# A change to a kernel

A Trainium2 kernel in raw Bass. Each change is traced through the code before it is run; then its result is given, and at the end why.

## The inputs

From the reference program:

~~~python
kernel_name = 'mk_gnn_resnorm_d4_gnn_r16_31a1ea'
~~~

The reference program's inputs, by name, type and shape:

~~~text
x: float32 [3125, 64]
src: int32 [103125]
dst: int32 [103125]
edge_attr_16: float32 [103125, 16]
edge_type_16: int32 [103125]
edge_type_4: int32 [103125]
edge_weight1: float32 [103125, 1]
L0_gnn_We: float32 [16, 64]
L0_gnn_be: float32 [64]
L0_gnn_W1: float32 [64, 64]
L0_gnn_b1: float32 [64]
L0_gnn_W2: float32 [64, 64]
L0_gnn_b2: float32 [64]
L1_gnn_We1: float32 [64, 128]
L1_gnn_as_e1: float32 [8, 16]
L1_gnn_ad_e1: float32 [8, 16]
L1_gnn_b_e1: float32 [128]
L1_gnn_bn1_g: float32 [128]
L1_gnn_bn1_b: float32 [128]
L1_gnn_We2: float32 [128, 256]
L1_gnn_as_e2: float32 [8, 32]
L1_gnn_ad_e2: float32 [8, 32]
L1_gnn_b_e2: float32 [32]
L1_gnn_Wd1: float32 [32, 128]
L1_gnn_as_d1: float32 [8, 16]
L1_gnn_ad_d1: float32 [8, 16]
L1_gnn_b_d1: float32 [128]
L1_gnn_bn2_g: float32 [128]
L1_gnn_bn2_b: float32 [128]
L1_gnn_Wd2: float32 [128, 512]
L1_gnn_as_d2: float32 [8, 64]
L1_gnn_ad_d2: float32 [8, 64]
L1_gnn_b_d2: float32 [64]
L2_gnn_W: float32 [4, 64, 64]
L2_gnn_b: float32 [4, 64]
L2_gnn_w_ih: float32 [192, 64]
L2_gnn_w_hh: float32 [192, 64]
L2_gnn_b_ih: float32 [192]
L2_gnn_b_hh: float32 [192]
L3_gnn_weight: float32 [16, 64, 64]
~~~

## The kernel

This version passes the check below. Parts that the changes do not touch are left out, as marked.

~~~python
from contextlib import ExitStack
import concourse.bass as bass
from concourse import mybir
ALU = mybir.AluOpType
ACT = mybir.ActivationFunctionType
AX = mybir.AxisListType.X
F32 = mybir.dt.float32
I32 = mybir.dt.int32
BF16 = mybir.dt.bfloat16
N, E, D = 3125, 103125, 64
NB = 25
NP = NB * 128
ACW = NP + 128
NS = 31
NS2 = 28
HALF = 50
NT = 806
NTP = 812
SP, SL = 116, 896
K = 13
NG = NT // K
BIG = 1.0e30
CHP = [(c, min(512, NP - c)) for c in range(0, NP, 512)]
CHUNKS = [(0, 4), (4, 4), (8, 4), (12, 1)]
NC_ = len(CHUNKS)
SW = 128 * NS
KG = 16
GR = [(c, min(KG, NT - c)) for c in range(0, NT, KG)]
NGR = len(GR)
SPL = 4064
class Sig:
    def __init__(self, sem, step=1):
        self.sem, self.step, self.sent, self.taken = sem, step, 0, 0
    def one(self):
        self.sent += self.step
        return self.sem, self.step
    def now(self):
        return self.sem, self.sent
    def next(self):
        self.taken += self.step
        return self.sem, self.taken
def build(nc, I, out):
    with ExitStack() as ctx:
        ctx.enter_context(nc.allow_non_contiguous_dma(reason="bias columns"))
        v, a, t, g, s = nc.vector, nc.scalar, nc.tensor, nc.gpsimd, nc.sync
        def sb(name, shape, dt=F32):
            return ctx.enter_context(nc.sbuf_tensor(name, shape, dt))
        def sig(name):
            return Sig(ctx.enter_context(nc.semaphore(name)))
        def dsig(name):
            return Sig(ctx.enter_context(nc.semaphore(name)), 16)
        def dram(name, shape, dt=F32):
            return nc.dram_tensor(name, shape, dt).ap()
        ps = [ctx.enter_context(nc.psum_tensor(f"ps{i}", [128, 512], F32)) for i in range(8)]
        V, A, T = sig("dve_done"), sig("act_done"), sig("pe_done")
        t2v, t2a, a2v = sig("pe_for_dve"), sig("pe_for_act"), sig("act_for_dve")
        const = sig("pool_consts")
        ident = sb("ident", [128, 128])
        iota = sb("iota", [128, 128])
        ones = sb("ones", [1, 128])
        srcT = sb("srcT_s", [128, NT], I32)
        dstT = sb("dstT_s", [128, NT], I32)
        rel = sb("rel", [128, NT])
        ns = sb("ns", [SP, SL])
        dst0 = sb("dst0", [128, 7], I32)
        start = sb("start", [128, NB], I32)
        xn = sb("xn", [128, NB, D])
        pool = sb("pool", [128, NP + 1600 + 18716])
        xT = pool[:, 0:NP]
        wl = pool[:, NP:NP + 1600]
        arena = pool[:, NP + 1600:NP + 1600 + 18716]
        ACC = sb("ACC", [128, 5 * SPL])
        acc4 = ACC[:, 0:4 * ACW].rearrange("p (i n) -> p i n", i=4)
        acc = acc4[:, 0, :]
        wsT = sb("wsT", [128, NTP])
        sdn = sb("sdn", [128, NB, 8])
        gates = acc4[:, 1, 0:1536]
# ... lines 78 to 84 stand in the diff
        onec = sb("onec", [128, 1])
        cfl = sb("cfl", [SP, 2])
        aux = sb("aux", [128, 2 * SP])
        frow = aux[0:8, :].rearrange("p (a q) -> p a q", a=2)
        node = sb("node", [128, NB], I32)
        relS = small[:, 208:240]
        winS = aux[0:1, 100:132].bitcast(I32)
        rel2, pidx, win2 = pool[:, 21830:21830 + NS2], pool[:, 21860:21861], pool[0:1, 21870:21870 + NS2].bitcast(I32)
        first2, low = aux[:, 0:NB].bitcast(I32), aux[:, NB:2 * NB].bitcast(I32)
        fpair = aux[:, 50:100].rearrange("p (b k) -> p b k", k=2)
        ne = arena[0:SP, 9000:9000 + SL]
        dstS = arena[0:SP, 0:SL + 2].bitcast(I32)
        srcS = arena[0:SP, 4000:4000 + SL].bitcast(I32)
        brow = arena[0:1, 2000:2000 + NT]
        cb = arena[0:SP, 3000:3016]
        ws = arena[0:SP, 8000:8000 + SL]
        sf, sa_, sb_ = (arena[0:SP, 5000 + SL * j:5000 + SL * (j + 1)] for j in range(3))
        wv = wsT[:, :].rearrange("p (q c) -> p c q", c=7)
        edge_d = dram("edge_d", (128 * NTP, 8))
        cnt_d = dram("cnt_d", (NS2 << 21, 1), BF16)
        cnt4 = cnt_d.rearrange("(b p j c) o -> b p (j c o)", b=NS2, p=128, c=128)
        key_d = dram("key_d", (SP, SL))
        flag_d = dram("flag_d", (4096, 2))
        cidx = arena[:, 17500:17500 + NT].bitcast(I32)
        cmul = arena[:, 10816:10816 + NT]
        cval = arena[:, 18306:18306 + 403].bitcast(BF16)
        keyT = arena[:, 10010:10010 + NT]
        et4 = arena[:, 11622:11622 + NT].bitcast(I32)
        ctmp = arena[:, 12428:12428 + NT].bitcast(I32)
        dlow = arena[:, 15750:15750 + SL].bitcast(I32)
        ctil = arena[:, 13234:13234 + NT].bitcast(I32)
        et4S = arena[0:SP, 14040:14040 + SL].bitcast(I32)
        krow = [ACC[:, ACW * (1 + j):ACW * (1 + j) + 2 * K * 128] for j in range(2)]
        same = [arena[:, 11622 + 256 * j:11622 + 256 * (j + 1)] for j in range(7)]
        zero = arena[:, 14950:15750].bitcast(BF16)
        types_in, key_out = dsig("types_in"), dsig("key_out")
        krow_in = [dsig("krow0_in"), dsig("krow1_in")]
        filled, flag0, flagged, counted = dsig("cnt_filled"), dsig("flag_zeroed"), dsig("flagged"), dsig("counted")
        counted_ready = sig("counts_ready")
        lists, srcs_in, next_in = dsig("lists_in"), dsig("srcS_in"), dsig("next_in")
        srcT_in = dsig("srcT_in")
        seg_d = dram("seg_d", (NGR, 128, 129))
        slot_d = dram("slot_d", (1, 4352))
        zeroed = dsig("edge_d_zeroed")
        mark = {}
        def barrier():
            for e in (v, a, t, g, s):
                for x in (V, A, T):
                    if x.sent:
                        e.wait_ge(*x.now())
                for x in (t2v, t2a, a2v):
                    if x.sent:
                        e.wait_ge(*x.now())
        def rv(x):
            return x[:, ::-1]
        HALVES = ((0, 403), (403, NT))
        def vector_scan(dst, src, back, init):
            v.wait_ge(*V.now())
            if back:
                v.tensor_tensor_scan(out=rv(dst), data0=rv(ne[:, :]), data1=rv(src), initial=init,
                                     op0=ALU.mult, op1=ALU.add).then_inc(*V.one())
            else:
                v.tensor_tensor_scan(out=dst, data0=ns[:, :], data1=src, initial=init,
                                     op0=ALU.mult, op1=ALU.add).then_inc(*V.one())
        def vector_carry(ends, back):
            er, cr = small[0:1, 0:SP], small[0:1, SP:2 * SP]
            res, cmp_ = small[0:SP, 232:233], small[0:SP, 236:237]
            v.wait_ge(*V.now())
            v.tensor_copy(cmp_, ends).then_inc(*V.one())
            mark["ends", back] = V.now()
            v.wait_ge(*t2v.next())
            v.tensor_copy(er, ps[5][0:1, 0:SP]).then_inc(*V.one())
            v.memset(cr[:, SP - 1:SP] if back else cr[:, 0:1], 0.0).then_inc(*V.one())
            v.wait_ge(*V.now())
            if back:
                v.tensor_tensor_scan(out=rv(cr[:, 0:SP - 1]), data0=rv(frow[0:1, 1, 1:SP]), data1=rv(er[:, 1:SP]),
                                     initial=0.0, op0=ALU.mult, op1=ALU.add).then_inc(*V.one())
            else:
                v.tensor_tensor_scan(out=cr[:, 1:SP], data0=frow[0:1, 0, 0:SP - 1], data1=er[:, 0:SP - 1],
                                     initial=0.0, op0=ALU.mult, op1=ALU.add).then_inc(*V.one())
# ... lines 165 to 358 left out
        def sync_prep():
            s.dma_start(srcT[:, :], I["srcT"][:, :]).then_inc(*srcT_in.one())
            s.dma_start(dstT[:, :], I["dstT"][:, :]).then_inc(*lists.one())
            s.dma_start(cst[:, :], I["cst"][:, :]).then_inc(*lists.one())
# ... lines 363 to 593 left out
        gat_w = dsig("gat_w")
        def sync_weights(kin, C, W_in, as_in, ad_in):
            HC = 8 * C
# ... lines 597 to 690 left out
        scale_mm, scaled, turned, turn_out = sig("gat_scale_mm"), sig("gat_scaled"), sig("gat_turned"), sig("gat_turn_out")
        slot_hot, slot_mm, slot_add = sig("gat_slot_hot"), sig("gat_slot_mm"), sig("gat_slot_add")
        A5 = ACC[:, :].rearrange("p (i n) -> p i n", i=5)
        CHS = [(c, min(512, SW - c)) for c in range(0, SW, 512)]
        nsum = pool[:, 16300:16300 + ACW]
        frs, grs, nrow = (ACC[0:1, SPL * j:SPL * (j + 1)] for j in (2, 3, 4))
        QS, CS = 16, SW // 16
# ... lines 698 to 704 left out
        part_in, share_out = dsig("slot_parts_in"), dsig("shares_out")
# ... lines 706 to 711 left out
        def sync_slot_rows(gi):
# ... lines 713 to 718 left out
            elif gi == 18:
                s.wait_ge(*slot_out.now())
                s.dma_start(relS[:, 0:NS], row_d[0, 0:SW].rearrange("(b p) -> p b", p=128)).then_inc(*rel_in.one())
                firsts = row_d[0, 0:SW].rearrange("(b c) -> b c", c=128)[:, 0]
                s.dma_start(first_s, firsts.partition_broadcast(128)).then_inc(*rel_in.one())
                by_seg = slot_d[0, 0:SW].rearrange("(q c) -> q c", q=QS).unsqueeze(0).to_broadcast([8, QS, CS])
                s.dma_start(neg[:, 0:CS], by_seg).then_inc(*neg_in.one())
                ends = slot_d[0, CS:CS + SW].rearrange("(q c) -> q c", q=QS)[:, 0:1].unsqueeze(0).to_broadcast([8, QS, 1])
                s.dma_start(neg[:, CS:CS + 1], ends).then_inc(*neg_in.one())
        def vector_slot_map(gi):
# ... lines 729 to 735 left out
            elif gi == 7:
                v.wait_ge(*V.now())
                v.tensor_copy(winS[:, 0:NS], nrow[:, 0:SW].rearrange("o (b c) -> o b c", c=128)[:, :, 0]).then_inc(*V.one())
# ... lines 739 to 765 left out
        PLANES = {16: (72, 2, 64), 32: (100, 3, 64), 64: (106, 5, 96)}
        BK = (0, 1, 2, 3, 5, 6, 7)
        STORES = ((0, 8), (8, 8), (16, 8), (24, 1))
        def gat(name, kin, C, dst, following, bn):
            HC = 8 * C
            RW = HC + 8
            M, NPL, MX = PLANES[C]
            RS = M * NPL
            mxc = M * (NPL - 1) + MX
            nout = 128 if dst is None else C
            S, R = {16: (4, 3), 32: (2, 3), 64: (2, 2)}[C]
            PIECE = 128 // C
            TURN, BACK, EXP = (7, 15, 11) if C == 64 else (-1, 11, 7)
# ... lines 779 to 792 left out
            layer = "abcd".index(name)
            p0, p1 = EARLY + (BESIDE + MERGED) * layer, NT - BESIDE - MERGED - LATE
            tm0, to0, tq0 = tile_mm.sent, tile_oh.sent, tile_out.sent
            pk0, et0, mx0, lg0, pb0, wr0 = (x.sent for x in (packed, eT, mxT, logit, prob, wready))
            sc_0, sd_0, tn0, to_0, hot0, smm0, sad0 = (
                x.sent for x in (scale_mm, scaled, turned, turn_out, slot_hot, slot_mm, slot_add))
# ... lines 799 to 803 left out
            def sync_table():
                if layer == 0:
# ... lines 806 to 819 left out
            def vector_table():
# ... lines 821 to 840 left out
                v.memset(ACC[:, 0:NPL * SPL], 0.0).then_inc(*V.one())
# ... lines 842 to 891 left out
            RT = 32 if C == 64 else 48
            OHT = 24 if C == 64 else 32
# ... lines 894 to 951 left out
            def vector_edge_weights(gi):
# ... lines 953 to 963 left out
                for c1, m in halves(gi):
                    j = c1 - c
                    for q in range(j, j + m, PIECE):
                        n_ = min(PIECE, j + m - q)
                        gv = rows[:, q:q + n_, 8:RW].rearrange("p k (h c) -> p k h c", h=8)
                        product = v.tensor_tensor(out=gv, in0=gv,
                                                  in1=wk[:, q:q + n_, :].unsqueeze(3).to_broadcast([128, n_, 8, C]),
# ... lines 971 to 979 left out
            def vector_pass():
                vector_edge_prepare(0)
                for gi in range(NGR):
# ... lines 983 to 985 left out
                    if layer == 0:
# ... lines 987 to 993 left out
            def planes(tile):
                st, k = tile // S, tile % S
                if C == 16:
                    return [ps[2 * (st % R) + k // 2][0:M, 256 * (k % 2):256 * (k % 2) + 256]]
                if C == 32:
                    return [ps[2 * (st % R) + k][0:M, 0:384]]
                return [ps[2 * (st % R) + k][0:M, 0:512], ps[4 + st % R][0:M, 128 * k:128 * k + 128]]
            def scalar_slots(tile, reg):
# ... lines 1002 to 1008 left out
                win = A5[0:M, :, tile:SPL]
                pl = planes(tile)
                if C == 64:
# ... lines 1012 to 1014 left out
                else:
                    a.activation(win[:, 0:NPL, bass.ds(reg, 128)], pl[0].rearrange("p (i c) -> p i c", c=128),
# ... lines 1017 to 1037 left out
                r = 8 * n
                t.wait_ge(logit.sem, lg0 + gi + 1)
                t.transpose(mC[:, 0:r], ml[0:r, :], ident[0:r, 0:r])
                t.wait_ge(prob.sem, pb0 + gi + 1)
                t.transpose(pC[:, 0:r], et[0:r, b, :], ident[0:r, 0:r]).then_inc(*mxT.one())
            def tensor_tile(tile):
                if tile % 8 == 0:
                    t.wait_ge(wready.sem, wr0 + half_no[tile] + 1)
                    t.wait_ge(tile_oh.sem, to0 + half_no[tile] + 1)
                if tile % S == 0 and tile >= R * S:
                    t.wait_ge(tile_out.sem, tq0 + set_of(tile) - R)
                pl, oh = planes(tile), ohr[:, tile % OHT, :]
                for i in range(NPL):
                    o = pl[i // 4][:, 128 * (i % 4):128 * (i % 4) + 128]
                    mm = t.matmul(o, gbr[:, tile % RT, M * i:M * i + M], oh, start=True, stop=True)
                if tile % S == S - 1 or tile == NT - 1:
                    mm.then_inc(*tile_mm.one())
            def tensor_pass():
                tensor_turn_scores(0)
                tensor_turn_back(0)
                for gi in range(NGR):
                    c, n = GR[gi]
                    if TURN < 0 and gi + 1 < NGR:
                        tensor_turn_scores(gi + 1)
                    for k in range(n):
                        tensor_tile(c + k)
                        if k == TURN and gi + 1 < NGR:
                            tensor_turn_scores(gi + 1)
                        if k == BACK and gi + 1 < NGR:
                            tensor_turn_back(gi + 1)
            def gpsimd_pass():
                g.wait_ge(*tab.now())
                if layer == 0:
                    g.iota(pair_no, [[1, NT // 2]], base=0, channel_multiplier=0).then_inc(*pair_nos.one())
                for gi in range(NGR):
                    c0, n = GR[gi]
                    for c in range(c0, c0 + n):
                        if c >= RT and c % S == 0:
                            g.wait_ge(tile_mm.sem, tm0 + set_of(c - RT))
                        g.indirect_dma_start(
                            out=gbr[:, c % RT, 0:RW], out_offset=None, in_=ht,
                            in_offset=bass.IndirectOffsetOnAxis(ap=srcT[:, c:c + 1], axis=0)).then_inc(*gat_g[gi % 3].one())
                        if layer == 3:
                            scatter_counts(p0 + (p1 - p0) * c // NT, p0 + (p1 - p0) * (c + 1) // NT)
                g.wait_ge(*tile_out.now())
                s0 = p0 if layer < 3 else p1
                scatter_counts(s0, s0 + BESIDE)
            def gpsimd_merge():
                s0 = (p0 if layer < 3 else p1) + BESIDE
                for b in range(NS):
                    g.wait_ge(slot_mm.sem, smm0 + b + 1)
                    scatter_counts(s0 + b, s0 + b + 1)
                if layer == 3:
                    scatter_counts(s0 + NS, NT)
            def sync_pass():
                s.wait_ge(gat_sc.sem, sc0 + 16 * NB)
                s.wait_ge(*tab.now())
                if layer == 0:
                    for x in fseg_out:
                        s.wait_ge(*x.now())
                for gi in range(0, NGR, 2):
                    b, q, m, c = gi // 2 % 2, gi % 4, min(2, NGR - gi), GR[gi][0]
                    n = sum(GR[gi + i][1] for i in range(m))
                    if gi >= 4:
                        s.wait_ge(logit.sem, lg0 + gi - 2)
                    s.dma_start(seg[:, q:q + m, :], seg_d[gi:gi + m].rearrange("g p c -> p g c")).then_inc(*lists_g[b].one())
                    s.dma_start(sdl[:, q:q + m, :].rearrange("p b f -> p (b f)")[:, 0:8 * n],
                                sdt_d[:, 8 * c:8 * (c + n)]).then_inc(*lists_g[b].one())
                    if layer == 0:
                        sync_slot_rows(gi)
            vector_table()
            scalar_table()
            tensor_table()
            sync_table()
            gpsimd_table()
            vector_pass()
            scalar_pass()
            tensor_pass()
            sync_pass()
            gpsimd_pass()
# ... lines 1118 to 1123 stand in the diff
            wrow = pool[0:1, 1600:2112].rearrange("o (k p) -> o k p", k=4)
            crow = pool[0:1, 2112:2112 + 258].rearrange("o (k p) -> o k p", k=2)
            ps0, em0, cm0, cr0, sh0 = part_in.sent, ends_mm.sent, carry_mm.sent, carried.sent, share_out.sent
            def segments(x):
                return x.rearrange("h (q c) -> h q c", q=QS)
            def sync_slots():
                s.wait_ge(*tile_out.now())
                s.wait_ge(*wready.now())
                s.dma_start(xm, segments(m_)).then_inc(*part_in.one())
                s.dma_start(xw, segments(den)).then_inc(*part_in.one())
                if dst is not None:
                    s.dma_start(small[0:C, 0:1], dst[1].unsqueeze(1)).then_inc(*gat_b.one())
                else:
# ... lines 1137 to 1143 stand in the diff
                v.memset(nsum[:, :], 0.0).then_inc(*V.one())
                v.tensor_scalar(con, neg, 0.0, None, ALU.is_equal).then_inc(*V.one())
                v.tensor_reduce(out=whole[:, 0:1], in_=neg[:, 0:CS], axis=AX, op=ALU.add).then_inc(*V.one())
                v.tensor_reduce(out=whole[:, 1:2], in_=neg[:, 1:CS + 1], axis=AX, op=ALU.add).then_inc(*V.one())
                v.wait_ge(*V.now())
                v.tensor_scalar(whole[:, 2:4], whole[:, 0:2], 0.0, None, ALU.is_equal).then_inc(*V.one())
                mark["wholes"] = V.now()
                v.memset(crow[:, 0, 0:1], 0.0).then_inc(*V.one())
                v.memset(crow[:, 1, 128:129], 0.0).then_inc(*V.one())
                v.wait_ge(*t2v.next())
                v.tensor_copy(wrow, ps[7][0:1, 0:512].rearrange("o (k p) -> o k p", k=4)).then_inc(*V.one())
            def vector_scans(x, steps, op0, op1, left, right):
                v.tensor_tensor_scan(out=fl, data0=steps[:, 0:CS], data1=x, initial=left, op0=op0,
                                     op1=op1).then_inc(*V.one())
                v.tensor_tensor_scan(out=rv(fr), data0=rv(steps[:, 1:CS + 1]), data1=rv(x), initial=right, op0=op0,
                                     op1=op1).then_inc(*V.one())
            def vector_node(k, x, steps, op0, op1, start):
                vector_scans(x, steps, op0, op1, start, start)
                mark["ends", k] = V.now()
                v.wait_ge(ends_mm.sem, em0 + k + 1)
                v.tensor_tensor_scan(out=crow[:, 0, 1:129], data0=wrow[:, 2 * k, :], data1=ps[5][0:1, 0:128], initial=start,
                                     op0=op0, op1=op1).then_inc(*V.one())
                v.tensor_tensor_scan(out=rv(crow[:, 1, 0:128]), data0=rv(wrow[:, 2 * k + 1, :]),
                                     data1=rv(ps[5][0:1, 128:256]), initial=start, op0=op0, op1=op1).then_inc(*carried.one())
                v.wait_ge(carry_mm.sem, cm0 + k + 1)
                v.tensor_copy(cin, ps[6][:, 0:2]).then_inc(*V.one())
                v.wait_ge(*V.now())
                vector_scans(x, steps, op0, op1, cin[:, 0:1], cin[:, 1:2])
                v.wait_ge(*V.now())
            def vector_slots():
                v.wait_ge(*tile_mm.now())
                v.wait_ge(*tile_out.now())
                if layer == 0:
                    v.wait_ge(*neg_in.now())
                vector_wholes()
                v.wait_ge(part_in.sem, ps0 + 32)
                v.wait_ge(*V.now())
                vector_node(0, xm, neg, ALU.add, ALU.max, -BIG)
                v.tensor_tensor(out=fl, in0=fl, in1=fr, op=ALU.max).then_inc(*V.one())
                v.wait_ge(*V.now())
                v.tensor_tensor(out=xm, in0=xm, in1=fl, op=ALU.subtract).then_inc(*V.one())
                mark["slot_x"] = V.now()
                v.wait_ge(*a2v.next())
                v.tensor_tensor(out=xw, in0=xw, in1=fac, op=ALU.mult).then_inc(*V.one())
                v.wait_ge(*V.now())
                vector_node(1, xw, con, ALU.mult, ALU.add, 0.0)
                v.tensor_tensor(out=fl, in0=fl, in1=fr, op=ALU.add).then_inc(*V.one())
                v.wait_ge(*V.now())
                v.tensor_tensor(out=fl, in0=fl, in1=xw, op=ALU.subtract).then_inc(*V.one())
                v.wait_ge(*V.now())
                v.tensor_scalar(fl, fl, 1e-16, None, ALU.add).then_inc(*V.one())
                v.wait_ge(*V.now())
                v.reciprocal(fl, fl).then_inc(*V.one())
                v.wait_ge(*V.now())
                v.tensor_tensor(out=xw, in0=fl, in1=fac, op=ALU.mult).then_inc(*V.one())
                mark["shares"] = V.now()
            def scalar_shares():
                a.wait_ge(*mark["slot_x"])
                a.activation(fac, xm, ACT.Exp).then_inc(*a2v.one())
            def tensor_slots():
                t.wait_ge(*tile_out.now())
                t.wait_ge(*mark["wholes"])
                for k in range(4):
                    mm = t.transpose(ps[7][0:1, 128 * k:128 * k + 128], whole[:, k:k + 1], ident[:, :])
                mm.then_inc(*t2v.one())
                for k in range(2):
                    t.wait_ge(*mark["ends", k])
                    t.transpose(ps[5][0:1, 0:128], fl[:, CS - 1:CS], ident[:, :])
                    t.transpose(ps[5][0:1, 128:256], fr[:, 0:1], ident[:, :]).then_inc(*ends_mm.one())
                    t.wait_ge(carried.sem, cr0 + k + 1)
                    t.transpose(ps[6][:, 0:1], crow[:, 0, 0:128], ident[0:1, 0:1])
                    t.transpose(ps[6][:, 1:2], crow[:, 1, 1:129], ident[0:1, 0:1]).then_inc(*carry_mm.one())
            def blocks(j):
                return range(4 * j, min(4 * j + 4, NS)) if 0 <= j < len(CHS) else ()
            def vector_merge():
                v.wait_ge(*V.now())
                for j in range(len(CHS) + 1):
                    if j < len(CHS):
                        c, w_ = CHS[j]
                        for i in range(NPL):
                            v.wait_ge(scale_mm.sem, sc_0 + j * NPL + i + 1)
                            x = A5[0:M, NPL - 1 - i, c:c + w_]
                            v.tensor_tensor(out=x, in0=x, in1=ps[(j * NPL + i) % 3][0:M, 0:w_],
                                            op=ALU.mult).then_inc(*scaled.one())
                    for b in blocks(j - 1):
                        if b >= 2:
                            v.wait_ge(slot_mm.sem, smm0 + b - 1)
                        v.tensor_tensor(out=shot[b % 2], in0=iota[:, :], in1=relS[:, b:b + 1].to_broadcast([128, 128]),
                                        op=ALU.is_equal).then_inc(*slot_hot.one())
                        if b:
                            vector_slot_add(b - 1)
                vector_slot_add(NS - 1)
            held = {}
            def vector_slot_add(b):
                if b % 16 == 0:
                    n = min(16, NS - b)
                    _, held["regs"] = nc.values_load_multi_w_load_instructions(
                        winS[0:1, b:b + n], engines=[mybir.EngineType.DVE], min_val=0, max_val=NP,
                        skip_runtime_bounds_check_because="node numbers of slots, counted up from 0")
                v.wait_ge(slot_mm.sem, smm0 + b + 1)
                if b:
                    v.wait_ge(*slot_add.now())
                win = nsum[0:nout, bass.ds(held["regs"][b % 16], 128)]
                v.tensor_tensor(out=win, in0=win, in1=ps[5 + b % 2][0:nout, 0:128], op=ALU.add).then_inc(*slot_add.one())
            def scalar_merge():
                for b in range(NS):
                    a.wait_ge(turned.sem, tn0 + b + 1)
                    if b >= 2:
                        a.wait_ge(slot_mm.sem, smm0 + b - 1)
                    a.activation(ybuf[b % 2][:, 0:nout], ps[3 + b % 2][:, 0:nout], ACT.Copy).then_inc(*turn_out.one())
            def tensor_node(b):
                t.wait_ge(turn_out.sem, to_0 + b + 1)
                t.wait_ge(slot_hot.sem, hot0 + b + 1)
                if b >= 2:
# ... lines 1258 to 1274 stand in the diff
                            t.wait_ge(turn_out.sem, to_0 + b - 1)
                        for i in range(NPL):
# ... lines 1277 to 1282 stand in the diff
            def vector_mean():
                if dst is not None:
                    v.wait_ge(gat_b.sem, b0_ + 16)
                    v.wait_ge(*slot_add.now())
                    v.tensor_scalar(dst[0][0:C, 0:NP], nsum[0:C, 0:NP], 0.125, small[0:C, 0:1], ALU.mult,
                                    ALU.add).then_inc(*V.one())
            vector_slots()
            sync_slots()
            scalar_shares()
            tensor_slots()
            vector_merge()
            scalar_merge()
            tensor_merge_slots()
            gpsimd_merge()
            vector_mean()
            for e in (v, a, t, g, s):
                e.wait_ge(*slot_add.now())
            barrier()
        def batchnorm():
            p = small[:, 0:8]
            part = small[:, 16:41]
            x = nsum[:, 0:N]
            o = xT[:, 0:N]
            def vector_bn():
                v.wait_ge(*bn_in.now())
                v.tensor_scalar(x, x, p[:, 0:1], None, ALU.add).then_inc(*V.one())
                v.wait_ge(*V.now())
                v.tensor_reduce(out=part, in_=x.rearrange("p (b n) -> p b n", b=25), axis=AX,
                                op=ALU.add).then_inc(*V.one())
                v.wait_ge(*V.now())
                v.tensor_reduce(out=p[:, 3:4], in_=part, axis=AX, op=ALU.add).then_inc(*V.one())
                v.wait_ge(*V.now())
                v.tensor_scalar(p[:, 3:4], p[:, 3:4], 1.0 / N, None, ALU.mult).then_inc(*V.one())
                v.wait_ge(*V.now())
                v.tensor_scalar(x, x, p[:, 3:4], None, ALU.subtract).then_inc(*V.one())
                v.wait_ge(*V.now())
                v.tensor_tensor(out=o, in0=x, in1=x, op=ALU.mult).then_inc(*V.one())
                v.wait_ge(*V.now())
                v.tensor_reduce(out=part, in_=o.rearrange("p (b n) -> p b n", b=25), axis=AX,
                                op=ALU.add).then_inc(*V.one())
                v.wait_ge(*V.now())
                v.tensor_reduce(out=p[:, 4:5], in_=part, axis=AX, op=ALU.add).then_inc(*V.one())
                v.wait_ge(*V.now())
                v.tensor_scalar(p[:, 4:5], p[:, 4:5], 1.0 / N, 1e-5, ALU.mult, ALU.add).then_inc(*V.one())
                mark["bn_var"] = V.now()
                v.wait_ge(*a2v.next())
                v.reciprocal(p[:, 5:6], p[:, 5:6]).then_inc(*V.one())
                v.wait_ge(*V.now())
                v.tensor_tensor(out=p[:, 5:6], in0=p[:, 5:6], in1=p[:, 1:2], op=ALU.mult).then_inc(*V.one())
                v.memset(xT[:, N:NP], 0.0).then_inc(*V.one())
                mark["bn_scale"] = V.now()
            def scalar_bn():
                a.wait_ge(*mark["bn_var"])
                a.activation(p[:, 5:6], p[:, 4:5], ACT.Sqrt).then_inc(*a2v.one())
                a.wait_ge(*mark["bn_scale"])
                a.activation(o, x, ACT.Relu, bias=p[:, 2:3], scale=p[:, 5:6]).then_inc(*A.one())
            vector_bn()
            scalar_bn()
            barrier()
        gat("a", 64, 16, None, (128, 32, I[L + "We2"], I[L + "as_e2"], I[L + "ad_e2"]),
            (I[L + "b_e1"], I[L + "bn1_g"], I[L + "bn1_b"]))
        batchnorm()
        gat("b", 128, 32, (xT, I[L + "b_e2"]), (32, 16, I[L + "Wd1"], I[L + "as_d1"], I[L + "ad_d1"]), None)
        gat("c", 32, 16, None, (128, 64, I[L + "Wd2"], I[L + "as_d2"], I[L + "ad_d2"]),
            (I[L + "b_d1"], I[L + "bn2_g"], I[L + "bn2_b"]))
        batchnorm()
        gat("d", 128, 64, (xT, I[L + "b_d2"]), None, None)
        vector_add_transposed()
        tensor_add_transposed(xT)
        norm_and_transpose()
        barrier()
        idx_in, w2 = dsig("idx_in"), dsig("w2_in")
        for dst_, src_ in ((ew, "ewT"), (idx16, "et16T")):
            s.dma_start(dst_, I[src_][:, :]).then_inc(*idx_in.one())
        wc = wl[0:D + 1, 0:256]
        both, wzr, wnn = acc4[:, 0, :], wl[:, 256:384], wl[:, 384:512]
        bih, bhh, brz = wl[:, 640:643], wl[:, 643:646], wl[:, 646:648]
        r_, z_, n_ = (gates[:, 512 * j:512 * (j + 1)] for j in range(3))
        GATES = [(256 * i, 256) for i in range(11)] + [(2816, NP - 2816)]
        NCOL = len(GATES)
# ... lines 1363 to 1366 left out
        ring = [x.bitcast(BF16).rearrange("p (j c) -> p j c", c=128) for x in (
            arena[:, 10550:13750], arena[:, 13750:16950], *(
                ACC[:, 2 * ACW + 3200 * j:2 * ACW + 3200 * (j + 1)] for j in range(4)))]
# ... lines 1370 to 1719 left out
                a.activation(both[D:2 * D, 0:NP], xT[0:D, :], ACT.Copy).then_inc(*state.one())
                scalar_rows(0, 0, AHEAD)
            scalar_rows(r0, AHEAD, AHEAD + 5)
            if stp:
                scalar_gate_rz(stp - 1, NCOL - 1)
            scalar_rows(r0, AHEAD + 5, AHEAD + 7)
            if stp:
                scalar_gate_n(stp - 1, NCOL - 1)
            scalar_rows(r0, AHEAD + 7, AHEAD + 8)
            if stp:
                scalar_state(stp - 1, NCOL - 1)
            scalar_rows(r0, AHEAD + 8, NB)
            for i in range(NCOL - 2):
                scalar_gate_rz(stp, i)
                scalar_gate_n(stp, i)
                if not last:
                    scalar_state(stp, i)
            scalar_gate_rz(stp, NCOL - 2)
            if last:
                scalar_gate_n(stp, NCOL - 2)
                scalar_gate_rz(stp, NCOL - 1)
                scalar_gate_n(stp, NCOL - 1)
            else:
                scalar_rows(r0 + NB, 0, 1)
                scalar_row_high(r0 + NB, 1)
                scalar_gate_n(stp, NCOL - 2)
                scalar_row_mid(r0 + NB, 1)
                scalar_rows(r0 + NB, 2, 3)
                scalar_state(stp, NCOL - 2)
                scalar_rows(r0 + NB, 3, AHEAD)
        for stp in range(5):
            vector_step(stp)
        for stp in range(5):
            scalar_step(stp)
            tensor_step(stp)
            sync_counts(stp)
        barrier()
        vector_add_transposed()
        tensor_add_transposed(xT)
        norm_and_transpose()
        barrier()
        w3 = wl[0:D, 0:1024]
        w3_in = dsig("w3_in")
        s.dma_start(w3, I["L3_W"][:, :]).then_inc(*w3_in.one())
        t.wait_ge(*w3_in.now())
        tb = dram("t3", (NP, 1024))
        table_stage(tb, w3, D, 1024, 2)
        barrier()
        edge_pass("l3", tb, idx16)
        v.tensor_scalar(acc[0:D, 0:NP], acc[0:D, 0:NP], 0.0, None, ALU.max).then_inc(*V.one())
        mark["relu3"] = V.now()
        t.wait_ge(*mark["relu3"])
        tensor_add_transposed(acc)
        vector_add_transposed()
        vector_layernorm()
        scalar_layernorm()
        stored = dsig("stored")
        s.wait_ge(*mark["normed"])
        s.dma_start(out[0:24 * 128, :].rearrange("(b p) f -> p b f", p=128), xn[:, 0:24, :]).then_inc(*stored.one())
        s.dma_start(out[24 * 128:N, :], xn[0:N - 24 * 128, 24, :]).then_inc(*stored.one())
        s.wait_ge(*stored.now())
def kernel(**inputs):
    import numpy as np
    import concourse.bacc as bacc
    from concourse.bass_utils import run_bass_kernel_spmd as run
    nc = bacc.Bacc("TRN2", target_bir_lowering=False, num_devices=1)
    a = {k: np.asarray(v) for k, v in inputs.items()}
    arr = {}
    def pad(v, n, fill=0):
        return np.concatenate([v, np.full((n - v.shape[0],) + v.shape[1:], fill, v.dtype)])
    def lay_t(v, fill=0):
        return pad(v, NT * 128, fill).reshape(NT, 128).T
    arr["srcT"] = lay_t(a["src"])
    dpad = np.concatenate([np.full(1, -1, a["dst"].dtype), pad(a["dst"], NGR * KG * 128 + 1, N)])
    rows = np.stack([dpad[t * 128:t * 128 + 130] for t in range(NGR * KG)])
    arr["dstR"] = np.repeat(rows.reshape(NGR, KG, 1, 130), 8, axis=2).reshape(NGR, 8 * KG, 130)
    nxt = rows[:NT, 2:].copy()
    nxt[:, 127] = -1
    arr["dstN"] = nxt.T
    arr["dst0"] = pad(dpad[1::128], 896, N)[:896].reshape(7, 128).T
# ... lines 1800 to 1806 stand in the diff
    arr["et4S"] = pad(a["edge_type_4"], SP * SL).reshape(SP, SL)
    arr["et4T"] = lay_t(a["edge_type_4"])
    arr["et16T"] = lay_t(a["edge_type_16"])
    arr["ewT"] = lay_t(a["edge_weight1"][:, 0])
    d = np.concatenate([np.full(1, -1, a["dst"].dtype), pad(a["dst"], SP * SL + 1, N)])
    arr["dstS"] = np.stack([d[p * SL:p * SL + SL + 2] for p in range(SP)])
    arr["srcS"] = pad(a["src"], SP * SL).reshape(SP, SL)
    arr["x"] = pad(a["x"], NP)
    arr["xT"] = arr["x"].T
    ea = pad(a["edge_attr_16"], NT * 128).T
    arr["eaT"] = np.concatenate([ea, np.ones((1, NT * 128), ea.dtype)])
    for k, v in a.items():
        if k.startswith(("L0", "L1")) or k == "L2_gnn_b":
            arr[k] = v
    arr["L2_W"] = a["L2_gnn_W"].transpose(2, 0, 1).reshape(D, 4 * D)
    arr["L2_wih"] = a["L2_gnn_w_ih"].T
    arr["L2_whh"] = a["L2_gnn_w_hh"].T
    arr["L2_bih"] = a["L2_gnn_b_ih"].reshape(3, D).T
    arr["L2_bhh"] = a["L2_gnn_b_hh"].reshape(3, D).T
    arr["L3_W"] = a["L3_gnn_weight"].transpose(1, 0, 2).reshape(D, 16 * D)
    arr = {"i_" + k: np.ascontiguousarray(v) for k, v in arr.items()}
    aps = {k[2:]: nc.dram_tensor(k, v.shape, mybir.dt.from_np(v.dtype), kind="ExternalInput").ap()
           for k, v in arr.items()}
    out = nc.dram_tensor("o", (N, D), F32, kind="ExternalOutput").ap()
    build(nc, aps, out)
    r = run(nc, [arr], core_ids=[0])
    return r.results[0]["o"]
~~~

## The check

Each version is built for the chip and then run in the instruction-level simulator with its race detector on. The run must end, and the outputs must be finite and agree with the reference within bounds. A version can fail by a data race, a semaphore race, a deadlock, NaN or inf, wrong values, a read of memory that it has not written, or a refusal by the build. The simulator fills memory that was never written with NaN and refuses most reads of bytes that still belong to an earlier tile.

## Change 1, to the kernel above

~~~diff
--- before.py
+++ after.py
@@ -78,7 +78,8 @@
         idx16 = acc4[:, 1, 1536:1536 + NT].bitcast(I32)
         ew = acc4[:, 1, 1536 + NT:1536 + 2 * NT]
         cst = sb("cst_s", [128, 1676])
-        hx = {16: cst[0:8, 0:144], 32: cst[0:8, 144:444], 64: cst[0:8, 444:1004]}
+        hx = {16: [cst[32 * r:32 * r + 8, 0:144] for r in range(3)], 32: [cst[32 * r:32 * r + 8, 144:444] for r in range(3)],
+              64: [cst[32 * r:32 * r + 8, 444:1004] for r in range(3)]}
         sel = {16: cst[:, 1004:1260], 32: cst[:, 1260:1356], 64: cst[:, 1356:1676]}
         endT = sb("endT", [128, NT])
         small = sb("small", [128, 240])
@@ -1118,6 +1119,7 @@
             ybuf = [pool[:, 19700 + 128 * j:19828 + 128 * j] for j in range(2)]
             shot = [pool[:, 19956 + 128 * j:20084 + 128 * j] for j in range(2)]
             m_, den = A5[MX:MX + 8, NPL - 1, 0:SW], A5[0:8, 0, 0:SW]
+            share = [pool[32 * r:32 * r + 8, 4000:4000 + SW] for r in range(3)]
             xm, xw, fl, fr, fac = (pool[:, 256 * j:256 * j + CS] for j in range(5))
             con = pool[:, 1280:1280 + CS + 1]
             cin, whole = pool[:, 1536:1538], pool[:, 1540:1544]
@@ -1137,7 +1139,10 @@
                     for j, x in enumerate(bn):
                         s.dma_start(small[:, j:j + 1], x.unsqueeze(1)).then_inc(*bn_in.one())
                 s.wait_ge(*mark["shares"])
-                s.dma_start(segments(den), xw).then_inc(*share_out.one())
+                if layer:
+                    s.wait_ge(share_out.sem, sh0)
+                for r in range(3):
+                    s.dma_start(segments(share[r]), xw).then_inc(*share_out.one())
                 if following is not None:
                     sync_weights(*following)
             def vector_wholes():
@@ -1258,17 +1263,19 @@
                     t.wait_ge(slot_add.sem, sad0 + b - 1)
                 t.matmul(ps[5 + b % 2][0:nout, 0:128], ybuf[b % 2][:, 0:nout], shot[b % 2], start=True,
                          stop=True).then_inc(*slot_mm.one())
+            def tensor_scales(j, i0, i1):
+                if j < len(CHS):
+                    c, w_ = CHS[j]
+                    for i in range(i0, min(i1, NPL)):
+                        n, p = j * NPL + i, NPL - 1 - i
+                        if n >= 3:
+                            t.wait_ge(scaled.sem, sd_0 + n - 2)
+                        t.matmul(ps[n % 3][0:M, 0:w_], hx[C][n % 3][:, M * p:M * p + M], share[n % 3][:, c:c + w_],
+                                 start=True, stop=True).then_inc(*scale_mm.one())
             def tensor_merge_slots():
-                t.wait_ge(share_out.sem, sh0 + 16)
+                t.wait_ge(share_out.sem, sh0 + 48)
                 for j in range(len(CHS) + 1):
-                    if j < len(CHS):
-                        c, w_ = CHS[j]
-                        for i in range(NPL):
-                            n, p = j * NPL + i, NPL - 1 - i
-                            if n >= 3:
-                                t.wait_ge(scaled.sem, sd_0 + n - 2)
-                            t.matmul(ps[n % 3][0:M, 0:w_], hx[C][:, M * p:M * p + M], den[:, c:c + w_], start=True,
-                                     stop=True).then_inc(*scale_mm.one())
+                    tensor_scales(j, 0, 3 if j else NPL)
                     for b in blocks(j - 1):
                         t.wait_ge(scaled.sem, sd_0 + NPL * j)
                         if b >= 2:
@@ -1277,6 +1284,8 @@
                             mm = t.matmul(ps[3 + b % 2][:, 0:nout], A5[0:M, i, 128 * b:128 * b + 128],
                                           sel[C][0:M, nout * i:nout * i + nout], start=(i == 0), stop=(i == NPL - 1))
                         mm.then_inc(*turned.one())
+                        if b == 4 * (j - 1):
+                            tensor_scales(j, 3, NPL)
                         if b:
                             tensor_node(b - 1)
                 tensor_node(NS - 1)
@@ -1800,7 +1809,8 @@
     cst = np.zeros((128, 1676), np.float32)
     for o, q, c, m, n in ((0, 1004, 16, 72, 128), (144, 1260, 32, 100, 32), (444, 1356, 64, 106, 64)):
         f = np.arange(8 * c)
-        cst[f // c, o + 8 + f] = 1
+        for r in (0, 32, 64):
+            cst[r + f // c, o + 8 + f] = 1
         cst[(8 + f) % m, q + n * ((8 + f) // m) + f % n] = 1
     arr["cst"] = cst
     arr["dstT"] = lay_t(a["dst"], N)
~~~

### Trace

1. Hunks in order.
 - `hx`: each entry becomes a list of three views of `cst`, at partitions 0, 32 and 64, 8 rows each.
 - `share`: three views of `pool` at partitions 32r to 32r+7, columns 4000 to 4000+SW.
 - `sync_slots`: one DMA from `xw` into `den` becomes three into `share[r]`, each adding 16 to `share_out`, with a wait for `sh0` when `layer` is nonzero.
 - `tensor_merge_slots`: the wait goes from `sh0 + 16` to `sh0 + 48`. Scale matmuls move to `tensor_scales`, use `hx[C][n % 3]` and `share[n % 3]`, and are split at i = 3 around the first turn of each chunk.
 - Host: `cst[r + f // c, o + 8 + f] = 1` for r in 0, 32, 64.

2. Does the new `cst` hold the same expansion in each group? For C=16, f runs 0 to 127, so rows are r+0 to r+7 and columns 8 to 135, inside 0:144. For C=32 the columns are 152 to 407, inside 144:444. For C=64 they are 452 to 963, inside 444:1004. `sel` begins at 1004 and is untouched. Slices of `M * NPL` columns are 144, 300 and 530, all inside the views. The full [128, 1676] array is loaded by `s.dma_start(cst[:, :], I["cst"][:, :])`, so rows 32 to 39 and 64 to 71 are written.

3. Are the operands legal? `hx[C][n % 3]` and `share[n % 3]` start on the same partition, 0, 32 or 64, with K=8. The Trainium skill's TensorE page wants the row position to match where both operands start, at multiples of 32. The output starts at partition 0 with M = 72, 100 or 106 and at most 512 fp32 columns, one bank.

4. Row tiles may now run at the same time; can two of them write one bank? The PSUM page warns that different row tiles must not write one bank together. Row group is n % 3 and the bank is `ps[n % 3]`, so a bank always gets the same group, and neighbours use different banks. The turns go to `ps[3 + b % 2]` and nodes to `ps[5 + b % 2]`. Bank sharing is closed by the index itself.

5. Is a bank rewritten while VectorE still reads it? Matmul n waits for `sd_0 + n - 2`, so products 0 to n-3 are complete, and n-3 is the last reader of that bank. For n = 0, 1, 2 there is no such wait, but `tensor_slots` has waited for `tile_out.now()`, the last evacuation of the tile pass.

6. Does the semaphore count hold? Layer 0 has `sh0` = 0, three DMAs end at 48, and TensorE waits for 48, which needs all of them complete. Layer 1 has `sh0` = 48 and waits for 96. No wait falls on an intermediate value among the three DMAs. The added `s.wait_ge(share_out.sem, sh0)` makes the sync queue itself see the earlier total before adding more. Shapes agree: 8 × 16 × 248 against [128, 248].

7. `den` is no longer overwritten. Does its old content now leak into the sums? `den` is rows 0 to 7 of plane 0. Columns o to o+7 of `hx` are zero, so the scale matmul yields 0 for those rows and VectorE multiplies `den` by 0. The matching `sel` rows are also zero because f starts at row 8. `den` was a finite sum, so 0 results. The rows at `MX` of the last plane likewise meet zero columns: for C=64 rows 96 to 103 of plane 4 are flat 520 to 527, past 8+511.

8. Does the split deadlock? `CHS` has 8 chunks; j runs 0 to 8. At j=0 all NPL scales go out, and VectorE follows them with its chunk-0 products.
 - C=64, j=1: scales n = 5, 6, 7 wait for scaled 3, 4, 5, all chunk 0, which VectorE does first. Block 0 waits for scaled 5, is turned, then n = 8, 9 wait for scaled 6, 7. VectorE gives these from n = 5, 6, already issued.
 - VectorE waits in j=1 for n = 8, 9, which depend on no one-hot of block 0. The order is therefore possible.

9. Middle trip, j=4, C=64: block 12 waits for scaled 20 and for turn_out 11. ScalarE item 10 needs slot_mm 9; nodes up to 10 have been issued by the end of trip 3. n = 23, 24 need scaled 21, 22. VectorE reaches them after `vector_slot_add(10)`, which needs slot_mm 11, node 10, already issued. Then node 11 needs the one-hot of block 11, made in VectorE's trip 3. No cycle forms.

10. Last trip, j=8: both `tensor_scales` calls are skipped by `if j < len(CHS)`, blocks 28 to 30 run and `tensor_node(30)` ends. For NPL = 2 or 3 the second call's range is empty. For j = 1 to 7 `blocks(j - 1)` always contains `4 * (j - 1)`, so the scales i = 3 and 4 are never dropped. In total 8·NPL scales match VectorE's count.

11. Who else holds `pool` columns 4000 to 7967? Printed merge users are 0 to 1543, 1600 to 2369, `nsum` 16300 to 19627, `ybuf` and `shot` 19700 to 20211. The count buffers `cidx` and `cval`, if `scatter_counts` uses them, lie at 22300 and above. All are disjoint. Pass buffers there are free by `mark["shares"]`: VectorE has waited for `tile_mm` and `tile_out`, and sync for `tile_out` and `wready`.

12. The share region covers `wl[:, 800:1600]` and the first 3168 columns of `arena`. `sync_weights(*following)` is issued right after and may land while TensorE reads `share`. Its destinations are left out, so whether it stays below `wl` column 800 (HC is at most 512 for one weight matrix) cannot be shown. Where `neg` lives is also left out.

13. Is `share` still read when the next layer fills `pool`? Every engine waits for `slot_add.now()` and the barrier; the last adds depend on the last turns, which depend on all scales.

14. Weighing: no printed line yields a failure. The riskiest new access is `share[n % 3]` being read beside the next weights' DMA; no printed line closes that part, while the start at column 4000, 800 columns into `wl`, leaves room for a 512-column matrix. The other risk, row tiles sharing a bank, is closed by `ps[n % 3]` paired with `hx[C][n % 3]`. The forecast is a pass, with a data race in the hidden weights region as the main alternative.

Verdict before the run: it passes the check (chance of passing: 72 in 100).

### Result

The version failed with a data race.

~~~text
RaceCondition: Single-core race (core 0)
WRITE(pool) without proper synchronization with prior op WRITE(pool) that updates shares_out to 16, but this WRITE only waited on shares_out >= 0. Both are SDMA packets (numbered per (queue, engine) ring, over the whole run, in the order their producers registered them): prior is packets on HWDGE queue of SP (qSPDynamicHW) engines 0,1,2,3,4,5,6,7 (#243 on engine 0); current is packets on HWDGE queue of SP (qSPDynamicHW) engines 0,1,2,3,4,5,6,7,8,9,10,11,12,13,14,15 (#248 on engine 0): the two DMAs spray these bytes over their engines differently (or the simulator does not know which engine mov [cut]
Prior Instruction I-30263 :  SP DMACopy wait:S[dve_done]>=1284 out=[dt.float32@pool_set+4000:[[23516, 8], [248, 16], [1, 248]]] in=[dt.float32@pool_set+256:[[23516, 128], [1, 1], [1, 248]]] queue=qSPDynamicHW mode=Copy oob_is_err=True cce_op=AluOpType.bypass single_packet=False ant_dge_precooked=False  update:S[shares_out]+=16
Current Instruction I-30268 :  SP DMACopy out=[dt.float32@pool_set+4224:[[23516, 128], [1, 256]]] in=[dt.float32@i_L1_gnn_ad_e2_set:[[0, 128], [1, 256]]] queue=qSPDynamicHW mode=Copy oob_is_err=True cce_op=AluOpType.bypass single_packet=False ant_dge_precooked=True  update:S[gat_w]+=16
~~~

## Trying a fix

Step 12 found it: `sync_weights` writes `i_L1_gnn_ad_e2` to `pool` 4224–4479, `wl` columns 1024–1279, unordered after the prior share DMA into 4000–7967. The message is cut after the engines. `share` must leave `wl`, which ends at 4800; waiting for `share_out` would leave TensorE's reads exposed.

~~~diff
--- before.py
+++ after.py
@@ -1120,5 +1120,5 @@
             shot = [pool[:, 19956 + 128 * j:20084 + 128 * j] for j in range(2)]
             m_, den = A5[MX:MX + 8, NPL - 1, 0:SW], A5[0:8, 0, 0:SW]
-            share = [pool[32 * r:32 * r + 8, 4000:4000 + SW] for r in range(3)]
+            share = [pool[32 * r:32 * r + 8, 4800:4800 + SW] for r in range(3)]
             xm, xw, fl, fr, fac = (pool[:, 256 * j:256 * j + CS] for j in range(5))
             con = pool[:, 1280:1280 + CS + 1]
~~~

`share` now fills columns 4800 to 8767, past all of `wl` and below `nsum` at 16300, so the next weights can land beside it. The new risk is the 800 columns 7968 to 8767, and the home of `neg`, which is left out. The region likely holds only pass buffers, which the waits for `tile_mm`, `tile_out` and `wready` retire. Counts are unchanged, so a pass is expected. Chance of passing: 83 in 100.

The patched version passed the check.

The run confirms that moving `share` past `wl` cures the race. It was not run on a chip. The whole change and the overlap with the weights load are kept. "`share` must leave `wl`" is too strong: holding `sync_weights` until the scale matmuls are done would also cure it, at the cost of that overlap. That the new columns hold only pass buffers stays a guess at left-out lines.

## Why change 1 failed

The Trainium skill's DMA page gives the rule: one queue does not order a write after an earlier write; a wait on the first DMA's completion semaphore does. Before the change the weights did not wait for the shares either, but the shares went to `den` in `ACC`, outside `pool`.

On a chip this would be harm (not run): the shared bytes can keep only one writer's data, and the weights may land before TensorE reads `share`.

The trace in hindsight. Step 12 reached the place but counted one 512-column matrix and left open whether the weights stay below `wl` column 800. It named only TensorE's reads of `share`; the message pairs the weights' write with the share DMA's own write. The printed signature `sync_weights(kin, C, W_in, as_in, ad_in)` has three operands. With `HC = 8 * C` and C=64 after layer c, three pieces of 512 would make 1536, which fits `wl`'s 1600 columns but not 800. This inference, together with the missing wait, pointed to a likely race; the exact destination came only with the message.

Step 13 is incomplete: it tests the next layer's fill against the barrier, while the weights fill is issued earlier, in `sync_slots` itself. Step 14 repeats the 512 count and takes the 800 free columns as room, though it names a data race in the weights region as the main alternative. The counts recomputed in steps 6, 8 and 9 hold.

To carry over. When a new scratch view is carved from a shared buffer, compare its column range with every named region there, and count all operands of any prefetch DMA issued beside it. Where they overlap, look for a wait that orders the two accesses: being on the same DMA queue does not order a write after an earlier write.
